# A change to a kernel

A Trainium2 kernel in raw Bass. Each change is traced through the code before it is run; then its result is given, and at the end why.

## The inputs

From the reference program:

~~~python
kernel_name = 'mk_hybrid_d2_jaxref_r8_2b69cc'
~~~

The reference program's inputs, by name, type and shape:

~~~text
L0_attn_a_query: float32 [4, 512, 256]
L0_attn_a_w_q: float32 [256, 2048]
L0_attn_a_b_q: float32 [2048]
L0_attn_a_w_k: float32 [256, 2048]
L0_attn_a_b_k: float32 [2048]
L0_attn_a_w_v: float32 [256, 2048]
L0_attn_a_b_v: float32 [2048]
L0_attn_a_w_o: float32 [2048, 256]
L0_attn_a_b_o: float32 [256]
L0_attn_b_Wq: float32 [256, 256]
L0_attn_b_bq: float32 [256]
L0_attn_b_Wk: float32 [256, 128]
L0_attn_b_bk: float32 [128]
L0_attn_b_Wv: float32 [256, 128]
L0_attn_b_bv: float32 [128]
L0_attn_b_Wo: float32 [256, 256]
L0_attn_b_bo: float32 [256]
L0_attn_b_lq1: float32 [8]
L0_attn_b_lk1: float32 [8]
L0_attn_b_lq2: float32 [8]
L0_attn_b_lk2: float32 [8]
L0_attn_b_g_subln: float32 [16]
L0_ffn_weight: float32 [256, 256]
L0_ffn_bias: float32 [256]
L0_ffn_ln_gamma: float32 [256]
L0_ffn_ln_beta: float32 [256]
L1_attn_a_Wq: float32 [256, 256]
L1_attn_a_Wk: float32 [256, 256]
L1_attn_a_Wv: float32 [256, 256]
L1_attn_a_Wo: float32 [256, 256]
L1_attn_a_splat_positions: float32 [16, 8, 16]
L1_attn_a_splat_directions: float32 [16, 8, 16]
L1_attn_a_splat_log_scales: float32 [16, 8]
L1_attn_a_splat_log_amplitudes: float32 [16, 8]
L1_attn_a_directional_strength: float32 []
L1_attn_a_position_sensitivity: float32 []
L1_attn_a_gsa_strength: float32 []
L1_attn_b_Wq: float32 [256, 256]
L1_attn_b_Wk: float32 [256, 256]
L1_attn_b_Wv: float32 [256, 256]
L1_attn_b_Wo: float32 [256, 256]
L1_ffn_gate_weight: float32 [64, 256]
L1_ffn_inv_mapping: int32 [8, 8]
L1_ffn_mask_up_W: float32 [8, 256, 8]
L1_ffn_gate_W: float32 [8, 176, 256]
L1_ffn_gate_qa: float32 [8, 8, 8, 256]
L1_ffn_gate_qb: float32 [8, 8, 176, 8]
L1_ffn_gate_scale: float32 [8, 176]
L1_ffn_up_W: float32 [8, 176, 256]
L1_ffn_up_qa: float32 [8, 8, 8, 256]
L1_ffn_up_qb: float32 [8, 8, 176, 8]
L1_ffn_up_scale: float32 [8, 176]
L1_ffn_down_W: float32 [8, 256, 176]
L1_ffn_down_qa: float32 [8, 8, 8, 176]
L1_ffn_down_qb: float32 [8, 8, 256, 8]
L1_ffn_down_scale: float32 [8, 256]
L1_ffn_sh_gate_W: float32 [352, 256]
L1_ffn_sh_up_W: float32 [352, 256]
L1_ffn_sh_down_W: float32 [256, 352]
~~~

## The kernel

This version passes the check below. Parts that the changes do not touch are left out, as marked.

~~~python
from contextlib import ExitStack
import numpy as np
import concourse.bass as bass
from concourse import mybir
F32 = mybir.dt.float32
BF16 = mybir.dt.bfloat16
I32 = mybir.dt.int32
ACT = mybir.ActivationFunctionType
ALU = mybir.AluOpType
AX = mybir.AxisListType
B, T, D = 4, 512, 256
P = 128
NT = T // P
KD = D // P
# ... lines 15 to 23 left out
H1, DH1 = 16, 16
STRIP = 32
HG = P // STRIP
NG = H1 // HG
class Counter:
    def __init__(self, ctx, nc, name):
        self.sem = ctx.enter_context(nc.semaphore(name))
# ... lines 31 to 35 left out
    def at(self, turn, n):
        return turn * self.per + (self.base + n)
    def end(self, turns):
        self.base += self.per * turns
class Chain:
    PER = 64
    def __init__(self, c, name):
        self.counter = c.counter(name, 0)
        self.n = 0
        self.now = 0
    def link(self, eng, ins):
        ins.then_inc(self.counter.sem, 1)
        self.n += 1
        eng.wait_ge(self.counter.sem, self.counter.at(self.now, self.n))
    def begin_loop(self, eng):
        self.counter.base += self.n
        self.counter.per = self.PER
# ... lines 53 to 57 left out
    def end(self, turns):
        self.counter.end(turns)
# ... lines 60 to 65 left out
        sb = self.sb
# ... lines 67 to 80 left out
        self.bank = ctx.enter_context(nc.psum_tensor("bank", [P, 8, 512], F32))
    def sb(self, name, shape, dt=F32, ctx=None):
        self.uses[name] = self.uses.get(name, 0) + 1
        if self.uses[name] > 1:
            name = f"{name}_{self.uses[name]}"
        return (ctx or self.ctx).enter_context(self.nc.sbuf_tensor(name, shape, dt))
    def counter(self, name, per, credit=0):
        if name not in self.signals:
            self.signals[name] = Counter(self.ctx, self.nc, name)
        self.signals[name].begin(per, credit)
        return self.signals[name]
    def x_cols(self, b, start, n):
        return self.x[:, bass.ds(b * TURN + start, n)]
def build_constants(c, x_dram):
# ... lines 95 to 98 left out
    with nc.Block() as block:
        @block.sync
        def _(sp):
# ... lines 102 to 105 left out
        def _(dve):
# ... lines 107 to 110 left out
        def _(pool):
# ... lines 112 to 123 left out
class Norm:
# ... lines 125 to 133 left out
    def vector(self, dve, turn, source, out, round=0):
# ... lines 135 to 164 left out
    def end(self):
        for s in (self.stats_done, self.moments_done, self.var_ready, self.rstd_ready,
                  self.xn_ready, self.xT_filled, self.xT_ready):
            s.end(B)
def build_ffn(c, w_dram, bias_dram, affine_dram):
    nc = c.nc
    norm = Norm(c, rounds=2)
    loaded = [c.counter(f"ffn_loaded{i}", 16) for i in range(3)]
# ... lines 173 to 181 left out
    with ExitStack() as ctx:
# ... lines 183 to 191 left out
        def _(sp):
# ... lines 193 to 196 left out
        def _(dve):
# ... lines 198 to 228 left out
        def _(pool):
# ... lines 230 to 233 left out
        def _(pe):
# ... lines 235 to 254 left out
        def _(act):
# ... lines 256 to 262 left out
def build_big_attention(c, w_dram, wo_dram, bo_dram):
    nc = c.nc
    scale = float(1.0 / np.sqrt(np.float32(DH0)))
# ... lines 266 to 285 left out
    with ExitStack() as ctx:
        w = c.sb("big_w", [P, 2, PACK0], ctx=ctx)
        wo = c.sb("big_wo", [P, 2, D], ctx=ctx)
# ... lines 289 to 314 left out
        def _(sp):
# ... lines 316 to 329 left out
        def _(pe):
            def project(slot, part):
                def cols(k):
                    return w[:, slot, k * QKV0 + part * DH0:k * QKV0 + (part + 1) * DH0]
                if part < 2:
                    for k in range(KD):
                        last = nc.tensor.matmul(c.bank[:, (QV, K)[part], :], cols(k), c.xnT[:, k, :],
                                                start=(k == 0), stop=(k == KD - 1))
                else:
                    for t in range(NT):
                        for k in range(KD):
                            last = nc.tensor.matmul(c.bank[:, QV, t * P:(t + 1) * P],
                                                    c.xnT[:, k, t * P:(t + 1) * P], cols(k),
                                                    start=(k == 0), stop=(k == KD - 1))
                last.then_inc(proj_filled.sem, 1)
# ... lines 345 to 358 left out
            def values(u, slot):
# ... lines 360 to 414 left out
            def end(b):
                u = b * H0 + (H0 - 1)
                transposes(u, NT - 1)
                values(u, 1)
                add_head(u, b * pairs + (pairs - 1), 1, True)
# ... lines 420 to 422 left out
        def _(act):
            def copy_q(u, slot):
                act.wait_ge(bq_ready.sem, bq_ready.at(u, 1))
                act.wait_ge(proj_filled.sem, proj_filled.at(u, 1))
                nc.scalar.activation(qT[:, slot, :], c.bank[:, QV, :], ACT.Identity,
                                     bias=bq_scaled[:, slot:slot + 1], scale=scale).then_inc(qk_ready.sem, 1)
# ... lines 429 to 443 left out
            def copy_o(u, slot):
                act.wait_ge(ot_filled.sem, ot_filled.at(u, 1))
                nc.scalar.copy(oT[:, slot, :], c.bank[:, OTB, :]).then_inc(ot_ready.sem, 1)
# ... lines 447 to 461 left out
        def _(dve):
            def scale_bias(g, slot, u):
                dve.wait_ge(w_loaded[slot].sem, w_loaded[slot].at(g, 16))
                nc.vector.tensor_scalar_mul(bq_scaled[:, slot:slot + 1], w[:, slot, KD * QKV0:KD * QKV0 + 1],
                                            scale).then_inc(bq_ready.sem, 1)
            def copy_v(u, slot):
                dve.wait_ge(proj_filled.sem, proj_filled.at(u, 3))
                bias = w[:, slot, KD * QKV0 + 2:PACK0].rearrange("p (a n) -> p a n", a=1)
                nc.vector.tensor_tensor(v[:, slot, :, :], c.bank[:, QV, :].rearrange("p (t n) -> p t n", t=NT),
                                        bias.broadcast_to([P, NT, DH0]), ALU.add).then_inc(v_ready.sem, 1)
            def maximum(u, slot, i):
                dve.wait_ge(s_filled.sem, s_filled.at(u, i + 1))
                nc.vector.tensor_reduce(neg_max[:, slot, i:i + 1], c.bank[:, S0 + i % 2, 0:(i + 1) * P],
                                        axis=AX.X, op=ALU.max, negate=True).then_inc(max_ready.sem, 1)
# ... lines 476 to 509 left out
            def end(b):
                copy_pT(b * H0 + (H0 - 1), 1, NT - 1)
                dve.wait_ge(head_added.sem, head_added.at(b * H0, H0))
                for half in range(2):
                    xs = c.x_cols(b, half * 512, 512)
                    nc.vector.tensor_tensor(xs, xs, c.bank[:, Y0 + half, :], ALU.add)
# ... lines 516 to 518 left out
        def _(pool):
# ... lines 520 to 529 left out
def build_small_attention(c, kind, ins):
    nc = c.nc
    two = kind != "rope"
    QH = ins[f"{kind}_wq"].shape[-1]
    KH = ins[f"{kind}_wk"].shape[-1]
    VH = ins[f"{kind}_wv"].shape[-1]
# ... lines 536 to 540 left out
    wide = lambda n: [0, 1] if n == D else [0]
    plan = [("q", i) for i in wide(QH)] + [("k", i) for i in wide(KH)] + [("v", i) for i in wide(VH)]
    stacks_of = lambda what: [(f"{what} stack", h) for h in range(H1)]
    if kind == "rope":
        plan += stacks_of("q") + stacks_of("k")
# ... lines 546 to 553 stand in the diff
        if what.endswith("stack"):
            return "vector" if (part % 4 == 3 if what == "q stack" else part % 2) else "scalar"
        if what == "v":
            return "vector" if kind == "differential" else "scalar"
        return "scalar" if kind == "splat" and what in ("q", "k") else "vector"
    owner = [owner_of(s) for s in range(len(plan))]
    def bank_of(s):
        return 4 + s % 4
    def drains_up_to(s, eng):
        return sum(1 for o in owner[:s + 1] if o == eng)
# ... lines 564 to 580 stand in the diff
    inv_ready = c.counter("small_inv_ready", 2 * cells)
    kappa_ready = c.counter("small_kappa_ready", 1)
    weight_ready = c.counter("small_weight_ready", cells)
# ... lines 584 to 591 left out
    group_done = c.counter("small_group_done", NG if kind == "differential" else 0)
    square_ready = c.counter("small_square_ready", NG)
    rms_ready = c.counter("small_rms_ready", NG * NT)
# ... lines 595 to 606 stand in the diff
        pT = sb("pT", [P, 2, HG, NT, T])
        ROWS = NT * H1 * DH1
        arena = [pT[:, i // HG, i % HG, :, :].rearrange("p a b -> p (a b)") for i in range(2 * HG)]
        def in_arena(i, half, d=DH1):
            flat = arena[i][:, half * ROWS:half * ROWS + NT * H1 * d]
            return flat.rearrange("p (t h d) -> p t h d", t=NT, d=d)
        q_rows, k_rows = in_arena(0, 0), in_arena(0, 1, dk)
# ... lines 614 to 630 left out
        if kind == "differential":
            square = sb("square", [P, NT, HG, DH1])
            mean_sq = sb("mean_sq", [P, NT, HG])
            rms = sb("rms", [P, NT, HG])
        if two:
# ... lines 636 to 649 stand in the diff
        at_row = {"q": q_rows, "k": k_rows}
        def head_of(n):
            return n // group_cells, n // NT % HG, n % NT
# ... lines 653 to 659 stand in the diff
            def wait_drained(b, steps):
                for e in ("scalar", "vector"):
                    mine = [s for s in steps if owner[s] == e]
# ... lines 663 to 669 stand in the diff
                    at = (t % per_bank) * n
                    for k in range(KD):
                        last = nc.tensor.matmul(c.bank[:, bank_of(s), at:at + n], c.xnT[:, k, t * P:(t + 1) * P],
                                                w[:, k, :], start=(k == 0), stop=(k == KD - 1))
                return last
            def make_stack(s, what, h):
                at = PAD if what == "k" else 0
                for t in range(NT):
# ... lines 678 to 690 stand in the diff
                        pe.wait_ge(copied[e].sem, copied[e].at(b, copier[:last + 1].count(e)))
            def fill(b, s):
                what, part = plan[s]
                source = what.split()[0]
# ... lines 695 to 708 stand in the diff
                    for m in range(1 + two):
                        pe.wait_ge(exp_done[m].sem, exp_done[m].at(b, n - 1))
                width = (i + 1) * P
# ... lines 712 to 731 left out
            def values(b, g, key_tile):
# ... lines 733 to 748 left out
                last.then_inc(or_filled.sem, 1)
            for n in loads:
                if n in ("wq", "wk", "wv", "wo", "bo"):
# ... lines 752 to 758 stand in the diff
                pe.wait_ge(norm.xT_ready.sem, norm.xT_ready.at(b, KD))
                for s in range(len(plan)):
                    fill(b, s).then_inc(rows_filled.sem, 1)
                for e in ("scalar", "vector"):
                    pe.wait_ge(drained[e].sem, drained[e].at(b, drained[e].per))
# ... lines 764 to 791 left out
        def copy_pT(eng, b, n):
# ... lines 793 to 796 left out
            if copier[n] == "scalar":
                nc.scalar.copy(out, bank).then_inc(copied["scalar"].sem, 1)
# ... lines 799 to 801 left out
        def _(act):
            def drain(b, s):
                what, part = plan[s]
                act.wait_ge(rows_filled.sem, rows_filled.at(b, s + 1))
# ... lines 806 to 817 stand in the diff
                    act.wait_ge(max_ready[m].sem, max_ready[m].at(b, n + 1))
                    nc.scalar.activation(probs[m][:, n % 3, 0:width], c.bank[:, 2 * m + n % 2, 0:width], ACT.Exp,
                                         bias=neg_max[m][:, n:n + 1],
                                         accum_out=total[m][:, n:n + 1]).then_inc(exp_done[m].sem, 1)
            if kind == "differential":
                act.wait_ge(sums_ready.sem, sums_ready.at(0, 1))
                nc.scalar.activation(small[:, 2:4], small[:, 0:2], ACT.Exp).then_inc(setup_exp.sem, 1)
            if kind == "splat":
                act.wait_ge(loaded["logs"].sem, loaded["logs"].at(0, 16))
                act.wait_ge(loaded["scal"].sem, loaded["scal"].at(0, 16))
                logs = held["logs"]
                nc.scalar.activation(logs[:, 0, :], logs[:, 0, :], ACT.Exp, scale=-2.0)
                nc.scalar.activation(logs[:, 1, :], logs[:, 1, :], ACT.Exp)
                nc.scalar.activation(small[:, 0:1], held["scal"][:, 2:3], ACT.Exp, scale=-1.0)
                act.wait_ge(sums_ready.sem, sums_ready.at(0, 1))
                nc.scalar.activation(inv_norm[:, :], inv_norm[:, :], ACT.Sqrt).then_inc(setup_exp.sem, 1)
# ... lines 834 to 844 stand in the diff
                    if n < cells:
                        exponentials(b, n)
# ... lines 847 to 849 left out
                    if g >= 0 and n % group_cells == STRIPS_AT:
                        act.wait_ge(ov_filled.sem, ov_filled.at(b, g + 1))
                        nc.scalar.copy(ovT[:, :], c.bank[:, OV, :]).then_inc(ov_ready.sem, 1)
                for k in range(KD):
                    act.wait_ge(ot_filled.sem, ot_filled.at(b, k + 1))
                    nc.scalar.copy(attnT[:, k, :], c.bank[:, 4 + k, :]).then_inc(ot_ready.sem, 1)
        @block.vector
        def _(dve):
            link = lambda ins: chain.link(dve, ins)
            def setup_differential():
                for n in ("bq", "bk", "bv", "lam", "gsub"):
                    dve.wait_ge(loaded[n].sem, loaded[n].at(0, 16))
# ... lines 862 to 865 left out
                nc.vector.reduce_sum(small[:, 1:2], lam[:, 2, :], axis=AX.X).then_inc(sums_ready.sem, 1)
# ... lines 867 to 871 left out
            def setup_splat():
                for n in ("pos", "dir"):
                    dve.wait_ge(loaded[n].sem, loaded[n].at(0, 16))
                by_splat = work.rearrange("p (s d) -> p s d", d=DH1)
                link(nc.vector.tensor_tensor(work, raw_pos, raw_pos, ALU.mult))
                link(nc.vector.reduce_sum(half_p2[:, :], by_splat, axis=AX.X))
                link(nc.vector.tensor_scalar_mul(half_p2[:, :], half_p2[:, :], 0.5))
                link(nc.vector.tensor_tensor(work, raw_pos, raw_dir, ALU.mult))
                link(nc.vector.reduce_sum(p_dir[:, :], by_splat, axis=AX.X))
                link(nc.vector.tensor_tensor(work, raw_dir, raw_dir, ALU.mult))
# ... lines 882 to 905 stand in the diff
                link(nc.vector.reciprocal(small[:, 2:3], small[:, 1:2]))
                link(nc.vector.tensor_scalar(small[:, 3:4], small[:, 2:3], 0.15, 0.03, ALU.mult, ALU.min))
                link(nc.vector.tensor_scalar(small[:, 4:5], small[:, 3:4], -1.0, 1.0, ALU.mult, ALU.add))
                link(nc.vector.reciprocal(small[:, 6:7], small[:, 4:5]))
                link(nc.vector.tensor_tensor(small[:, 5:6], small[:, 6:7], small[:, 3:4], ALU.mult))
            def drain_biased(what, part, bank):
                rows = {"q": q_rows, "k": k_rows, "v": v_rows}[what]
# ... lines 913 to 922 left out
            def drain_rotated(b, what, part, bank):
                rows = {"q": q_rows, "k": k_rows}[what]
# ... lines 925 to 927 left out
                if before:
                    dve.wait_ge(drained["vector"].sem, drained["vector"].at(b, before))
# ... lines 930 to 937 left out
                    last = nc.vector.tensor_tensor(turned[1][:, t, :, 8:16], sub(odd), sub(wide(cos)), ALU.mult)
                link(last)
# ... lines 940 to 975 stand in the diff
                if splits.index(what):
                    dve.wait_ge(split_ready.sem, split_ready.at(b, splits.index(what)))
                source = source.rearrange("p t h d -> p (t h) d")
                compact = lambda a: a[:, 0:NT * H1 * d].rearrange("p (u d) -> p u d", d=d)
                left, (high, middle, low) = compact(rest), map(compact, part_of)
                link(nc.vector.tensor_copy(high, source))
                link(nc.vector.tensor_tensor(left, source, high, ALU.subtract))
                link(nc.vector.tensor_copy(middle, left))
                link(nc.vector.tensor_tensor(low, left, middle, ALU.subtract))
                at = PAD if side == "k" else 0
                places = parts[side][:, :, :, at:at + P].rearrange("p t h (c d) -> p (t h) c d", d=DH1)
                for i, part in enumerate((high, middle, low)):
                    for place in [n for n in range(8) if (n % 3 if side == "k" else n // 3) == i]:
                        last = nc.vector.tensor_copy(places[:, :, place, 0:d], part)
                last.then_inc(split_ready.sem, 1)
            def drain(b, s):
                what, part = plan[s]
                dve.wait_ge(rows_filled.sem, rows_filled.at(b, s + 1))
# ... lines 994 to 1001 stand in the diff
                dve.wait_ge(s_filled[m].sem, s_filled[m].at(b, n + 1))
                nc.vector.tensor_reduce(neg_max[m][:, n:n + 1], c.bank[:, 2 * m + n % 2, 0:(n % NT + 1) * P],
                                        axis=AX.X, op=ALU.max, negate=True).then_inc(max_ready[m].sem, 1)
            def mix(b, n):
                dve.wait_ge(weight_ready.sem, weight_ready.at(b, n + 1))
                p0, p1 = (probs[m][:, n % 3, 0:(n % NT + 1) * P] for m in range(2))
                nc.vector.scalar_tensor_tensor(p0, p1, weight[:, n:n + 1], p0, ALU.mult, ALU.add).then_inc(p_ready.sem, 1)
            def attn_of(g):
                return attn[:, :, g * HG * DH1:(g + 1) * HG * DH1].rearrange("p t (h d) -> p t h d", d=DH1)
            def finish_group(b, g):
# ... lines 1012 to 1017 left out
                rows = c.bank[:, OR, :].rearrange("p (t h d) -> p t h d", t=NT, d=STRIP)[:, :, :, 0:DH1]
                scale = row_inv[:, :].rearrange("p (h t a) -> p t h a", t=NT, a=1).broadcast_to([P, NT, HG, DH1])
                nc.vector.tensor_tensor(out, rows, scale, ALU.mult).then_inc(or_read.sem, 1)
# ... lines 1021 to 1025 left out
                nc.vector.tensor_scalar(mean_sq[:, :, :], mean_sq[:, :, :], 1.0 / DH1, RMS_EPS,
                                        ALU.mult, ALU.add).then_inc(square_ready.sem, 1)
# ... lines 1028 to 1031 left out
            def apply_rms(b, g):
                out = attn_of(g)
                dve.wait_ge(rms_ready.sem, rms_ready.at(b, NT * (g + 1)))
                nc.vector.tensor_tensor(out, out, rms[:, :, :].rearrange("p t (h a) -> p t h a", a=1)
                                        .broadcast_to([P, NT, HG, DH1]), ALU.mult).then_inc(group_done.sem, 1)
# ... lines 1037 to 1043 left out
            else:
                for n in ("cos", "sin"):
                    dve.wait_ge(loaded[n].sem, loaded[n].at(0, 16))
# ... lines 1047 to 1049 left out
            with dve.Fori(0, B) as b:
                chain.turn(b)
                norm.vector(dve, b, lambda t: c.x_cols(b, t * D, D), lambda t: c.xn[:, t, :])
                for s in range(len(plan)):
# ... lines 1054 to 1065 stand in the diff
                        maximum(b, n, 0)
                    if two and n < cells:
                        maximum(b, n, 1)
# ... lines 1069 to 1077 left out
                for half in range(2):
                    dve.wait_ge(y_filled.sem, y_filled.at(b, half + 1))
# ... lines 1080 to 1084 left out
        def _(pool):
# ... lines 1086 to 1106 left out
    norm.end()
    chain.end(B)
    for s in (*loaded.values(), zeroed):
# ... lines 1110 to 1116 stand in the diff
        setup_exp.end(1)
    if kind == "splat":
        for s in (args_ready, features):
            s.end(B)
    if kind == "differential":
# ... lines 1122 to 1126 left out
    for s in (rows_filled, *drained.values(), s_filled[0], max_ready[0], exp_done[0], t_filled, *copied.values(),
              ov_filled, ov_ready, or_filled, or_read, group_done, ot_filled, ot_ready, y_filled):
        s.end(B)
E_ALL, F, K, R, TOPK = 64, 8, 8, 8, 6
I = 176
# ... lines 1132 to 1139 left out
def build_moe(c, ins):
# ... lines 1141 to 1144 left out
    loaded = {n: c.counter(f"moe_loaded_{i}", 16) for i, n in enumerate(("gate", "map"))}
# ... lines 1146 to 1165 left out
    with ExitStack() as ctx:
        sb = lambda name, shape, dt=F32: c.sb(f"moe_{name}", shape, dt, ctx=ctx)
# ... lines 1168 to 1172 left out
        index = sb("index", [E_ALL, 1], I32)
# ... lines 1174 to 1195 left out
        def cols(slot, name, rows=P, start=0, n=None):
# ... lines 1197 to 1201 left out
        def _(sp):
            sp.dma_start(gate[:, :, :], ins["moe_gate"]).then_inc(loaded["gate"].sem, 16)
            sp.dma_start(mapping[:, :], ins["moe_map"]).then_inc(loaded["map"].sem, 16)
            for slot in range(2):
                sp.dma_start(w[:, slot, :], ins["moe_w"][slot]).then_inc(w_loaded[slot].sem, 16)
# ... lines 1207 to 1214 left out
        def _(pool):
            nc.gpsimd.iota(index[:, :], pattern=[[0, 1]], base=0, channel_multiplier=1).then_inc(index_ready.sem, 1)
# ... lines 1217 to 1219 left out
        def _(pe):
# ... lines 1221 to 1369 left out
        def _(act):
# ... lines 1371 to 1378 left out
            def experts(turn, routed):
# ... lines 1380 to 1384 left out
                for u in range(-1, units + 1):
# ... lines 1386 to 1396 left out
                    if 0 <= u < units:
# ... lines 1398 to 1400 left out
                        nc.scalar.copy(hT_tail[:, u % 2, :], c.bank[0:TAIL, HB + 1, :]).then_inc(sig["hT_ready"].sem, 1)
# ... lines 1402 to 1405 left out
        def _(dve):
            link = lambda ins: chain.link(dve, ins)
            wide = lambda a, n: a.rearrange("p (u a) -> p u a", a=1).broadcast_to([a.shape[0], a.shape[1], n])
            def route(b):
# ... lines 1410 to 1417 left out
                nc.vector.tensor_tensor(scores, logits, wide(row[:, 0:NT], E_ALL), ALU.subtract).then_inc(arg_ready.sem, 1)
# ... lines 1419 to 1432 left out
                nc.vector.tensor_tensor(dense[:, :, :], scores, rest[:, :, 0:E_ALL], ALU.subtract).then_inc(dense_ready.sem, 1)
                dve.wait_ge(flat_filled.sem, flat_filled.at(b, 1))
                flat = c.bank[:, 2, 0:NT * E_ALL]
# ... lines 1436 to 1442 left out
                nc.vector.tensor_tensor(by_expert(all_dense), by_expert(all_dense), wide(row2[:, :], K),
                                        ALU.subtract).then_inc(arg_ready.sem, 1)
# ... lines 1445 to 1456 left out
            def experts(turn, routed):
# ... lines 1458 to 1475 left out
                def weigh(u):
                    wait("a_filled", u)
                    nc.vector.tensor_tensor(aw[:, :, :].rearrange("p t (k r) -> p t k r", k=K),
                                            c.bank[:, AB, :].rearrange("p (t k r) -> p t k r", t=NT, k=K),
                                            routing(u).broadcast_to([P, NT, K, 2 * R]), ALU.mult).then_inc(sig["aw_ready"].sem, 1)
                def weigh_down(u):
                    wait("a2_filled", u)
                    nc.vector.tensor_tensor(inner[:, u % 2, :, 0:KR].rearrange("p t (k r) -> p t k r", k=K),
                                            c.bank[:, AB, 0:NT * KR].rearrange("p (t k r) -> p t k r", t=NT, k=K),
                                            routing(u).broadcast_to([P, NT, K, R]), ALU.mult).then_inc(sig["aw2_ready"].sem, 1)
                def multiply(u, t):
# ... lines 1487 to 1489 left out
                    if routed:
                        by = share[:, b * NT + t, bass.ds(turn * 2 + slot, 1)]
                        ins = nc.vector.scalar_tensor_tensor(h, up, by, silu[:, t, :], ALU.mult, ALU.mult)
                    else:
                        ins = nc.vector.tensor_tensor(h, up, silu[:, t, :], ALU.mult)
                    ins.then_inc(sig["h_ready"].sem, 1)
# ... lines 1496 to 1528 left out
            dve.wait_ge(loaded["map"].sem, loaded["map"].at(0, 16))
# ... lines 1530 to 1555 left out
def build_store(c, out_dram):
    stored = c.counter("stored", 16)
    with c.nc.Block() as block:
        @block.sync
        def _(sp):
# ... lines 1561 to 1578 left out
def rows(w):
    return w.reshape(-1, P, w.shape[-1]).transpose(1, 0, 2)
def put(pack, name, v, row=0, col=0):
    at = AT[name][0] + col
    pack[row:row + v.shape[0], at:at + v.shape[1]] = v
def lay_out(a):
# ... lines 1585 to 1607 left out
    pos, direction = a["L1_attn_a_splat_positions"], a["L1_attn_a_splat_directions"]
    g["splat_pos"] = spread(pos.reshape(-1))
    g["splat_dir"] = spread(direction.reshape(-1))
    g["splat_logs"] = spread(np.stack([a["L1_attn_a_splat_log_scales"].reshape(-1),
# ... lines 1612 to 1622 stand in the diff
        table = f(angles).astype(np.float32).reshape(NT, P, DH1 // 2).transpose(1, 0, 2)
        g[f"rope_{n}"] = np.stack([table * np.float32(0.25), table], axis=1)
    m = {n[len("L1_ffn_"):]: v for n, v in a.items() if n.startswith("L1_ffn_")}
    g["moe_gate"] = rows(m["gate_weight"].T)
    g["moe_map"] = np.broadcast_to(m["inv_mapping"].reshape(1, -1), (E_ALL, E_ALL))
# ... lines 1628 to 1645 left out
    for i in range(2):
        f, part = F + i, slice(i * I, (i + 1) * I)
# ... lines 1648 to 1653 left out
def kernel(**inputs):
# ... lines 1655 to 1658 left out
    ins = {k: nc.dram_tensor(f"in_{k}", v.shape, mybir.dt.from_np(v.dtype), kind="ExternalInput").ap()
# ... lines 1660 to 1664 left out
~~~

## The check

Each version is built for the chip and then run in the instruction-level simulator with its race detector on. The run must end, and the outputs must be finite and agree with the reference within bounds. A version can fail by a data race, a semaphore race, a deadlock, NaN or inf, wrong values, a read of memory that it has not written, or a refusal by the build. The simulator fills memory that was never written with NaN and refuses most reads of bytes that still belong to an earlier tile.

## Change 1, to the kernel above

~~~diff
--- before.py
+++ after.py
@@ -546,8 +546,8 @@
     elif kind == "differential":
         plan += stacks_of("q") + stacks_of("k") + stacks_of("k2")
     else:
-        plan += stacks_of("q") + [("qf", 0), ("qf", 1)] + stacks_of("k") + [("kf", 0), ("kf", 1)]
-        plan += stacks_of("qf") + stacks_of("kf")
+        plan += [("qf", 0), ("qf", 1), ("kf", 0), ("kf", 1)]
+        plan += stacks_of("q") + stacks_of("k") + stacks_of("qf") + stacks_of("kf")
     splits = ("q", "k", "qf", "kf") if kind == "splat" else ("q", "k")
     def owner_of(s):
         what, part = plan[s]
@@ -564,17 +564,18 @@
     rows_filled = c.counter("rows_filled", len(plan))
     drained = {e: c.counter(f"rows_drained_{e}", drains_up_to(len(plan), e)) for e in ("scalar", "vector")}
     loads = {"differential": ("wq", "wk", "wv", "wo", "bq", "bk", "bv", "bo", "lam", "gsub"),
-             "splat": ("wq", "wk", "wv", "wo", "pos", "dir", "logs", "blocks", "masks", "scal"),
+             "splat": ("wq", "wk", "wv", "wo", "pos", "dir", "logs", "blocks", "wq_out", "wk_out", "scal"),
              "rope": ("wq", "wk", "wv", "wo", "cos", "sin")}[kind]
     loaded = {n: c.counter(f"small_loaded_{i}", 16) for i, n in enumerate(loads)}
     zeroed = c.counter("small_zeroed", 2)
     chain = Chain(c, "small_chain")
     split_ready = c.counter("small_split_ready", len(splits))
-    blocks_ready = c.counter("small_blocks_ready", 1)
+    feature_w_filled = c.counter("small_feature_w_filled", 1)
+    feature_w_ready = c.counter("small_feature_w_ready", 1)
     sums_ready = c.counter("small_sums_ready", 1)
     setup_exp = c.counter("small_setup_exp", 1)
-    args_ready = c.counter("small_args_ready", 2)
-    features = c.counter("small_features", 2)
+    args_ready = c.counter("small_args_ready", 1)
+    features = c.counter("small_features", 1)
     s_filled = [c.counter(f"small_s{m}_filled", cells) for m in range(2)]
     max_ready = [c.counter(f"small_max{m}_ready", cells) for m in range(2)]
     exp_done = [c.counter(f"small_exp{m}_done", cells) for m in range(2)]
@@ -595,12 +596,11 @@
     ot_filled = c.counter("small_ot_filled", KD)
     ot_ready = c.counter("small_ot_ready", KD)
     y_filled = c.counter("small_y_filled", 2)
-    HALVED = ("q stack", "k stack") if kind == "splat" else ()
     OV, OR = 6, 7
     VALUES_AT, STRIPS_AT, ROWS_AT, FINISH_AT, RMS_AT, AFTER = 3, 7, 8, 9, 14, 15
     with ExitStack() as ctx:
         sb = lambda name, shape, dt=F32: c.sb(f"{kind}_{name}", shape, dt, ctx=ctx)
-        held = {n: sb(n, list(ins[f"{kind}_{n}"].shape)) for n in loads if n not in ("pos", "dir")}
+        held = {n: sb(n, list(ins[f"{kind}_{n}"].shape)) for n in loads if n not in ("pos", "dir", "wq_out", "wk_out")}
         v_rows = sb("v_rows", [P, NT, VH // DH1, STRIP])
         ops = ("q", "k", "k2") if kind == "differential" else splits
         stack = {n: sb(f"{n}_stack", [P, H1, T], BF16) for n in ops}
@@ -636,14 +636,14 @@
             small = sb("small", [P, 8])
         if kind == "splat":
             half_p2, inv_norm, p_dir = (sb(n, [P, P]) for n in ("half_p2", "inv_norm", "p_dir"))
-            half_q2 = sb("half_q2", [P, NT * H1])
-            qf_rows, kf_rows = in_arena(2, 0), in_arena(2, 1)
-            features_at = arena[3][:, 0:ROWS].rearrange("p (i t h n) -> p i t h n", i=2, t=NT, n=8)
+            half_q2 = sb("half_q2", [P, 2 * NT * H1])
+            feature_rows = arena[2].rearrange("p (s t h d) -> p s t h d", s=2, t=NT, d=DH1)
+            features_at = arena[3].rearrange("p (i s t h n) -> p i s t h n", i=2, s=2, t=NT, n=8)
             gauss, tilt = features_at[:, 0], features_at[:, 1]
-            block_parts = sb("block_parts", [P, 2, H1, 16], BF16)
-            block_steps = arena[6][:, 0:5 * D].rearrange("p (i n) -> p i n", i=5)
-            square = arena[3][:, ROWS:2 * ROWS].rearrange("p (t d) -> p t d", d=DH1)
+            feature_w = sb("feature_w", [P, 2, KD, D])
+            square = arena[7]
             raw_pos, raw_dir, work = arena[4], arena[5], arena[7]
+            w_out = {f"w{n}_out": arena[i][:, 0:KD * D].rearrange("p (a b) -> p a b", a=KD) for i, n in enumerate("qk")}
         if kind == "rope":
             turned = [sb(f"turned{i}", [P, 2, H1, DH1]) for i in range(2)]
         block = ctx.enter_context(nc.Block())
@@ -653,7 +653,10 @@
         @block.sync
         def _(sp):
             for n in loads:
-                target = {"pos": lambda: raw_pos, "dir": lambda: raw_dir}.get(n, lambda: held[n][:])()
+                if n in ("pos", "dir"):
+                    target = raw_pos if n == "pos" else raw_dir
+                else:
+                    target = w_out[n] if n in ("wq_out", "wk_out") else held[n][:]
                 sp.dma_start(target, ins[f"{kind}_{n}"]).then_inc(loaded[n].sem, 16)
         @block.tensor
         def _(pe):
@@ -663,7 +666,7 @@
                     if mine:
                         pe.wait_ge(drained[e].sem, drained[e].at(b, drains_up_to(max(mine), e)))
             def project(s, what, part):
-                w = held[f"w{what}"]
+                w = feature_w[:, "qk".index(what[0])] if what in ("qf", "kf") else held[f"w{what}"]
                 n = w.shape[-1]
                 per_bank = 512 // n
                 for t in range(part * per_bank, (part + 1) * per_bank):
@@ -678,13 +681,17 @@
                     last = nc.tensor.matmul(c.bank[:, bank_of(s), t * P:(t + 1) * P], parts[what[0]][:, t, h, at:at + P],
                                             c.ident_bf[:, :], start=True, stop=True)
                 return last
-            def splat_products(s, side, part):
-                for t in (2 * part, 2 * part + 1):
-                    for h in range(H1):
-                        at = (t % 2) * D + h * 16
-                        last = nc.tensor.matmul(c.bank[:, bank_of(s), at:at + 16], stack[side][:, h, t * P:(t + 1) * P],
-                                                block_parts[:, "qk".index(side), h, :], start=True, stop=True)
-                return last
+            def make_feature_weights():
+                for n in ("wq_out", "wk_out", "blocks"):
+                    pe.wait_ge(loaded[n].sem, loaded[n].at(0, 16))
+                for side in range(2):
+                    for k in range(KD):
+                        for half in range(KD):
+                            at = k * D + half * P
+                            last = nc.tensor.matmul(c.bank[:, side, at:at + P],
+                                                    w_out["wq_out" if side == 0 else "wk_out"][:, half, k * P:(k + 1) * P],
+                                                    held["blocks"][:, half, :], start=True, stop=True)
+                last.then_inc(feature_w_filled.sem, 1)
             def wait_copied(b, first, last):
                 for e in ("scalar", "vector"):
                     if e in copier[first:last + 1]:
@@ -695,14 +702,10 @@
                 needs = [s - 4] if s >= 4 else []
                 if what.endswith("stack") and part == 0 and source in splits:
                     pe.wait_ge(split_ready.sem, split_ready.at(b, splits.index(source) + 1))
-                if what in ("qf", "kf") and part == 0:
-                    needs += [plan.index((f"{what[0]} stack", h)) for h in range(H1)]
                 wait_drained(b, needs)
-                if what in ("q", "k", "v"):
-                    return project(s, what, part)
                 if what.endswith("stack"):
                     return make_stack(s, source, part)
-                return splat_products(s, what[0], part)
+                return project(s, what, part)
             def scores(b, n):
                 g, j, i = head_of(n)
                 if n >= 2:
@@ -752,7 +755,8 @@
                     pe.wait_ge(loaded[n].sem, loaded[n].at(0, 16))
             pe.wait_ge(zeroed.sem, zeroed.at(0, zeroed.per))
             if kind == "splat":
-                pe.wait_ge(blocks_ready.sem, blocks_ready.at(0, 1))
+                make_feature_weights()
+                pe.wait_ge(feature_w_ready.sem, feature_w_ready.at(0, 1))
             with pe.Fori(0, B) as b:
                 pe.wait_ge(norm.xn_ready.sem, norm.xn_ready.at(b, NT))
                 norm.tensor(pe, (0, 1))
@@ -806,12 +810,13 @@
                 bank = c.bank[:, bank_of(s), :]
                 if what.endswith("stack"):
                     out = stack[what.split()[0]][:, part, :]
-                    if what in HALVED:
-                        return nc.scalar.activation(out, bank, ACT.Copy, scale=0.5)
                     return nc.scalar.copy(out, bank)
                 rows = {"q": q_rows, "k": k_rows, "v": v_rows}[what]
-                return nc.scalar.copy(rows[:, 2 * part:2 * part + 2, :, 0:DH1],
-                                      bank.rearrange("p (t h d) -> p t h d", t=2, d=DH1))
+                out = rows[:, 2 * part:2 * part + 2, :, 0:DH1]
+                source = bank.rearrange("p (t h d) -> p t h d", t=2, d=DH1)
+                if kind == "splat" and what != "v":
+                    return nc.scalar.mul(out, source, 0.5)
+                return nc.scalar.copy(out, source)
             def exponentials(b, n):
                 width = (n % NT + 1) * P
                 for m in range(1 + two):
@@ -834,11 +839,10 @@
             with act.Fori(0, B) as b:
                 norm.scalar(act, b, (0, 1))
                 for s in range(len(plan)):
-                    if plan[s] in (("qf", 1), ("kf", 1)):
-                        f = 0 if plan[s][0] == "qf" else 1
-                        act.wait_ge(args_ready.sem, args_ready.at(b, f + 1))
-                        nc.scalar.activation(gauss[:, :, :, :], gauss[:, :, :, :], ACT.Exp)
-                        nc.scalar.activation(tilt[:, :, :, :], tilt[:, :, :, :], ACT.Tanh).then_inc(features.sem, 1)
+                    if plan[s] == ("kf", 1):
+                        act.wait_ge(args_ready.sem, args_ready.at(b, 1))
+                        nc.scalar.activation(gauss[:, :, :, :, :], gauss[:, :, :, :, :], ACT.Exp)
+                        nc.scalar.activation(tilt[:, :, :, :, :], tilt[:, :, :, :, :], ACT.Tanh).then_inc(features.sem, 1)
                     if owner[s] == "scalar":
                         drain(b, s).then_inc(drained["scalar"].sem, 1)
                 for n in range(cells + AFTER):
@@ -882,24 +886,10 @@
                 nc.vector.reduce_sum(inv_norm[:, :], by_splat, axis=AX.X).then_inc(sums_ready.sem, 1)
                 dve.wait_ge(setup_exp.sem, setup_exp.at(0, 1))
                 link(nc.vector.tensor_scalar_add(inv_norm[:, :], inv_norm[:, :], 1e-8))
-                for n in ("blocks", "masks"):
-                    dve.wait_ge(loaded[n].sem, loaded[n].at(0, 16))
-                whole, masks = held["blocks"], held["masks"]
-                rounded, left, rounded2, left2, total_of = (block_steps[:, i, :] for i in range(5))
-                narrow = block_parts[:, :, :, :].rearrange("p s h n -> p s (h n)")
-                link(nc.vector.tensor_copy(narrow[:, 0, :], whole[:, :]))
-                link(nc.vector.tensor_copy(rounded, narrow[:, 0, :]))
-                link(nc.vector.tensor_tensor(left, whole[:, :], rounded, ALU.subtract))
-                link(nc.vector.tensor_copy(narrow[:, 0, :], left))
-                link(nc.vector.tensor_copy(rounded2, narrow[:, 0, :]))
-                link(nc.vector.tensor_tensor(left2, left, rounded2, ALU.subtract))
+                dve.wait_ge(feature_w_filled.sem, feature_w_filled.at(0, 1))
                 for side in range(2):
-                    mask = lambda i: masks[:, 3 * side + i:3 * side + i + 1]
-                    link(nc.vector.tensor_scalar(total_of, rounded, mask(0), None, ALU.mult))
-                    link(nc.vector.scalar_tensor_tensor(total_of, rounded2, mask(1), total_of, ALU.mult, ALU.add))
-                    last = nc.vector.scalar_tensor_tensor(narrow[:, side, :], left2, mask(2), total_of, ALU.mult, ALU.add)
-                    link(last)
-                nc.vector.memset(c.wait_mark[:, :], 0.0).then_inc(blocks_ready.sem, 1)
+                    last = nc.vector.tensor_copy(feature_w[:, side, :, :].rearrange("p a b -> p (a b)"), c.bank[:, side, :])
+                last.then_inc(feature_w_ready.sem, 1)
                 nc.vector.reciprocal(inv_norm[:, :], inv_norm[:, :])
                 nc.vector.tensor_scalar(held["logs"][:, 1, :], held["logs"][:, 1, :], held["scal"][:, 1:2], None, ALU.mult)
                 link(nc.vector.tensor_scalar_add(small[:, 1:2], small[:, 0:1], 1.0))
@@ -940,36 +930,41 @@
                 out = rows[:, 2 * part:2 * part + 2, :, 0:DH1].rearrange("p t h (d e) -> p t h d e", e=2)
                 nc.vector.tensor_tensor(out[:, :, :, :, 0], turned[0][:, :, :, 0:8], turned[1][:, :, :, 0:8], ALU.subtract)
                 return nc.vector.tensor_tensor(out[:, :, :, :, 1], turned[0][:, :, :, 8:16], turned[1][:, :, :, 8:16], ALU.add)
-            def splat_features(b, what, s):
-                rows, feature = {"qf": (q_rows, qf_rows), "kf": (k_rows, kf_rows)}[what]
+            all_rows = lambda a: a.rearrange("p s t h n -> p (s t h) n")
+            per_splat = lambda a: a.rearrange("p (a n) -> p a n", a=1).broadcast_to([P, 2 * NT, H1 * 8])
+            by_tile = lambda a: a.rearrange("p s t h n -> p (s t) (h n)")
+            def squares(b):
+                dve.wait_ge(drained["scalar"].sem, drained["scalar"].at(b, 4))
+                link(nc.vector.tensor_tensor(square, arena[0], arena[0], ALU.mult))
+                link(nc.vector.reduce_sum(half_q2[:, :], square.rearrange("p (u d) -> p u d", d=DH1), axis=AX.X))
+                link(nc.vector.tensor_scalar_mul(half_q2[:, :], half_q2[:, :], 2.0))
+            def take_products(b, s):
+                dve.wait_ge(rows_filled.sem, rows_filled.at(b, s + 1))
+                side, first = "qk".index(plan[s][0][0]), bank_of(s) - 1
+                products = c.bank[:, first:first + 2, :].rearrange("p a (u n) -> p (a u) n", n=16)
+                rows = slice(side * NT * H1, (side + 1) * NT * H1)
+                half = half_q2[:, rows].rearrange("p (u a) -> p u a", a=1).broadcast_to([P, NT * H1, 8])
+                nc.vector.tensor_tensor(all_rows(gauss)[:, rows, :], products[:, :, 0:8], half, ALU.subtract)
+                nc.vector.tensor_copy(all_rows(tilt)[:, rows, :], products[:, :, 8:16]).then_inc(drained["vector"].sem, 2)
+            def arguments(b):
+                dve.wait_ge(drained["vector"].sem, drained["vector"].at(b, 4))
+                link(nc.vector.tensor_tensor(by_tile(gauss), by_tile(gauss), per_splat(half_p2[:, :]), ALU.subtract))
+                link(nc.vector.tensor_tensor(by_tile(tilt), by_tile(tilt), per_splat(p_dir[:, :]), ALU.subtract))
+                nc.vector.tensor_tensor(by_tile(gauss), by_tile(gauss), per_splat(held["logs"][:, 0, :]), ALU.mult)
+                nc.vector.tensor_tensor(by_tile(tilt), by_tile(tilt), per_splat(inv_norm[:, :]),
+                                        ALU.mult).then_inc(args_ready.sem, 1)
+            def make_features(b):
+                near, toward = (feature_rows[:, :, :, :, i * 8:(i + 1) * 8] for i in range(2))
+                dve.wait_ge(features.sem, features.at(b, 1))
+                for t in range(NT):
+                    last = nc.vector.tensor_tensor(near[:, 0, t], gauss[:, 0, t],
+                                                   held["logs"][:, 1, :].rearrange("p (h n) -> p h n", n=8), ALU.mult)
+                link(last)
                 flat = lambda a: a.rearrange("p t h n -> p (t h) n")
-                values = flat(rows)
-                link(nc.vector.tensor_tensor(square, values, values, ALU.mult))
-                link(nc.vector.reduce_sum(half_q2[:, :], square, axis=AX.X))
-                link(nc.vector.tensor_scalar_mul(half_q2[:, :], half_q2[:, :], 0.5))
-                dve.wait_ge(rows_filled.sem, rows_filled.at(b, s + 1))
-                first = bank_of(s) - 1
-                products = c.bank[:, first:first + 2, :].rearrange("p a (u n) -> p (a u) n", n=16)
-                nc.vector.tensor_tensor(flat(gauss), products[:, :, 0:8], half_q2[:, :].rearrange("p (u a) -> p u a", a=1)
-                                        .broadcast_to([P, NT * H1, 8]), ALU.subtract)
-                per_splat = lambda a: a.rearrange("p (a h n) -> p a h n", a=1, n=8).broadcast_to([P, NT, H1, 8])
-                nc.vector.tensor_copy(flat(tilt), products[:, :, 8:16]).then_inc(drained["vector"].sem, 2)
-                dve.wait_ge(drained["vector"].sem, drained["vector"].at(b, drains_up_to(s, "vector")))
-                link(nc.vector.tensor_tensor(gauss[:, :, :, :], gauss[:, :, :, :], per_splat(half_p2[:, :]), ALU.subtract))
-                link(nc.vector.tensor_tensor(tilt[:, :, :, :], tilt[:, :, :, :], per_splat(p_dir[:, :]), ALU.subtract))
-                nc.vector.tensor_tensor(gauss[:, :, :, :], gauss[:, :, :, :], per_splat(held["logs"][:, 0, :]), ALU.mult)
-                nc.vector.tensor_tensor(tilt[:, :, :, :], tilt[:, :, :, :], per_splat(inv_norm[:, :]),
-                                        ALU.mult).then_inc(args_ready.sem, 1)
-                f = 0 if what == "qf" else 1
-                dve.wait_ge(features.sem, features.at(b, f + 1))
-                near, toward = feature[:, :, :, 0:8], feature[:, :, :, 8:16]
-                if what == "qf":
-                    link(nc.vector.tensor_tensor(near, gauss[:, :, :, :], per_splat(held["logs"][:, 1, :]), ALU.mult))
-                    link(nc.vector.scalar_tensor_tensor(flat(toward), flat(near), held["scal"][:, 0:1],
-                                                        flat(tilt), ALU.mult, ALU.mult))
-                else:
-                    nc.vector.tensor_copy(near, gauss[:, :, :, :])
-                    link(nc.vector.tensor_tensor(toward, gauss[:, :, :, :], tilt[:, :, :, :], ALU.mult))
+                nc.vector.scalar_tensor_tensor(flat(toward[:, 0]), flat(near[:, 0]), held["scal"][:, 0:1],
+                                               flat(tilt[:, 0]), ALU.mult, ALU.mult)
+                nc.vector.tensor_copy(flat(near[:, 1]), flat(gauss[:, 1]))
+                link(nc.vector.tensor_tensor(flat(toward[:, 1]), flat(gauss[:, 1]), flat(tilt[:, 1]), ALU.mult))
             def split(b, what, source):
                 side = what[0]
                 d = dk if side == "k" else DH1
@@ -994,8 +989,6 @@
                 bank = c.bank[:, bank_of(s), :]
                 if what.endswith("stack"):
                     out = stack[what.split()[0]][:, part, :]
-                    if what in HALVED:
-                        return nc.vector.tensor_scalar(out, bank, 0.5, None, ALU.mult)
                     return nc.vector.tensor_copy(out, bank)
                 return drain_rotated(b, what, part, bank) if kind == "rope" else drain_biased(what, part, bank)
             def maximum(b, n, m):
@@ -1054,12 +1047,23 @@
                     what, part = plan[s]
                     if what in ("qf", "kf"):
                         if part == 1:
-                            splat_features(b, what, s)
-                            split(b, what, {"qf": qf_rows, "kf": kf_rows}[what])
+                            take_products(b, s)
                     elif owner[s] == "vector":
                         drain(b, s).then_inc(drained["vector"].sem, 1)
-                    if what in ("q", "k") and plan[s + 1][0] != what:
-                        dve.wait_ge(drained[owner[s]].sem, drained[owner[s]].at(b, drains_up_to(s, owner[s])))
+                    if kind == "splat":
+                        if (what, part) == ("v", 1):
+                            squares(b)
+                        if (what, part) == ("kf", 1):
+                            arguments(b)
+                            split(b, "q", q_rows)
+                            make_features(b)
+                            split(b, "k", k_rows)
+                        if what == "q stack" and part == 3:
+                            split(b, "qf", feature_rows[:, 0])
+                        if what == "k stack" and part == 3:
+                            split(b, "kf", feature_rows[:, 1])
+                    elif what in ("q", "k") and plan[s + 1][0] != what:
+                        dve.wait_ge(drained["vector"].sem, drained["vector"].at(b, drains_up_to(s, "vector")))
                         split(b, what, {"q": q_rows, "k": k_rows}[what])
                 for n in range(cells + AFTER):
                     if n < cells:
@@ -1110,7 +1114,8 @@
         s.end(1)
     split_ready.end(B)
     if kind == "splat":
-        blocks_ready.end(1)
+        feature_w_filled.end(1)
+        feature_w_ready.end(1)
     if two:
         kappa_ready.end(1)
         sums_ready.end(1)
@@ -1612,11 +1617,14 @@
                                        a["L1_attn_a_splat_log_amplitudes"].reshape(-1)]))
     g["splat_scal"] = spread(np.stack([a["L1_attn_a_directional_strength"], a["L1_attn_a_position_sensitivity"],
                                        a["L1_attn_a_gsa_strength"]]))
-    blocks = np.concatenate([pos.transpose(2, 0, 1), direction.transpose(2, 0, 1)], axis=2)
-    g["splat_blocks"] = np.tile(blocks.reshape(DH1, D), (8, 1))
-    orders = np.array([[0, 1, 2, 0, 1, 2, 0, 1], [0, 0, 0, 1, 1, 1, 2, 2]])
-    masks = 2.0 * (orders[:, :, None] == np.arange(3)).astype(np.float32)
-    g["splat_masks"] = np.repeat(masks.transpose(1, 0, 2).reshape(8, 6), DH1, axis=0)
+    for n in "qk":
+        g[f"splat_w{n}_out"] = rows(a[f"L1_attn_a_W{n}"])
+    blocks = np.zeros((KD, H1 // KD, DH1, H1 // KD, 16), np.float32)
+    for h in range(H1):
+        half, at = h // (H1 // KD), h % (H1 // KD)
+        blocks[half, at, :, at, 0:8] = pos[h].T
+        blocks[half, at, :, at, 8:16] = direction[h].T
+    g["splat_blocks"] = blocks.reshape(KD, P, P).transpose(1, 0, 2)
     inv_freq = np.float32(10000.0) ** (-np.arange(0, DH1, 2, dtype=np.float32) / np.float32(DH1))
     angles = (np.arange(T, dtype=np.float32)[:, None] * inv_freq[None, :]).astype(np.float32)
     for n, f in (("cos", np.cos), ("sin", np.sin)):
~~~

### Trace

1. The hunks, in order.
- Plan: `qf`/`kf` projections move ahead of all stacks.
- Counters: `masks` becomes `wq_out`, `wk_out`; `blocks_ready` becomes `feature_w_filled`/`feature_w_ready`; `args_ready` and `features` go to 1 per turn.
- Buffers: `half_q2` doubles, `feature_rows` is arena[2], `gauss`/`tilt` arena[3], `square` arena[7], `w_out` arena[0] and [1], `feature_w` is new.
- sync: DMA targets for the new loads.
- PE: `project` takes `feature_w`; `make_feature_weights` writes banks 0 and 1; `fill` loses the wait on all the q/k stacks before `qf`/`kf`.
- ACT: row drains scaled by 0.5; one Exp/Tanh pair per turn.
- DVE: setup copies; `squares`, `take_products`, `arguments`, `make_features`; the `HALVED` drain goes; new places for the four `split` calls.
- End of counters; host `blocks` and `w*_out`.

2. Plan indices for splat, taking width 256 for q, k and v: q 0-1, k 2-3, v 4-5, qf 6-7, kf 8-9, q stack 10-25, k stack 26-41, qf stack 42-57, kf stack 58-73. `bank_of` gives qf banks 6, 7 and kf banks 4, 5. `first = bank_of(s) - 1` gives 6 and 4, so each pair is contiguous. This closes.

3. Does setup order its accesses? PE waits `loaded` for `wq_out`, `wk_out`, `blocks`; each side writes four [128,128] pieces at columns 0, 128, 256, 384 of bank 0 or 1. All are single start/stop groups in disjoint columns, and by the Trainium skill's PSUM page a start clears bits, not data. DVE waits `feature_w_filled`, copies 512 columns per side, and increments `feature_w_ready`, which PE awaits before its loop. Every byte of `feature_w` is written first. Whether the unprinted zeroing touches arena[0] or [1] is in left-out lines.

4. Are the values consistent? Rows hold 0.5q, so 2.0·|0.5q|² = 0.5·|q|². Products come from unscaled projection weights. The dropped 0.5 on the stacks is now in the rows. Block columns run half, head, n, which is head*16+n. Consistent.

5. Shapes. arena size is 4*512 = 2048 elements: 2*4*16*16 = 2048 for `feature_rows`, 2*2*4*16*8 = 2048 for `features_at`, `reduce_sum` 128 groups of 16 into `half_q2` [P,128]. `by_tile` and `per_splat` are both [P,8,128]. All match.

6. Waits in the middle of a turn. `squares` waits scalar drains at 4, which are q0, q1, k0, k1. `take_products` increments vector drains by 2 at s=7 and 2 at s=9; `arguments` waits 4. ACT at s=9 waits `args_ready` 1, then signals `features`; DVE waits that in `make_features` after `split(b, "q")`, which needs nothing from ACT beyond its row drains. No cycle. PE at s=10 needs split count 1 and the drain of s=6: satisfied.

7. Arena reuse over turns: `square` in arena[7] is written after scalar drain 4 of the new turn, which follows `rows_filled` of that turn, hence PE's earlier reads of pT. The skill's TensorE page states that matmuls complete in program order, so this closes.

8. Where do the splits write? In `split`, `side = what[0]`, and `places = parts[side][:, :, :, at:at + P]`, with the copies covering all t and h. So `q` and `qf` share `parts["q"]`, and `k` and `kf` share `parts["k"]`. PE reads it in `make_stack`: `parts[what[0]][:, t, h, at:at + P]`, one head per stack step.

9. Before the change, was `parts["q"]` protected? The removed line `needs += [plan.index((f"{what[0]} stack", h)) for h in range(H1)]` made PE fill `qf` only after all 16 q stacks were drained, and DVE split `qf` only after waiting `rows_filled` for `qf` part 1. That gave the order between PE's reads and the overwrite. This wait is gone.

10. What replaces it? `if what == "q stack" and part == 3: split(b, "qf", feature_rows[:, 0])`. `part` is the head number, 0 to 15. At s=13 DVE's `drain` waited `rows_filled.at(b, 14)`, so DVE knows PE to have completed heads 0 to 3 only. Heads 4 to 15 may still have to be read from `parts["q"]`.

11. Could another wait inside `split` cover it? It waits `split_ready.at(b, 2)`, increments made by DVE's own q and k splits. The four links wait on DVE's own chain. None is a PE signal. Then `tensor_copy(places[:, :, place, 0:d], part)` writes every head.

12. Run PE meanwhile. Fill s=14 (head 4) needs drain of s=10 (scalar); s=15 needs 11 and s=16 needs 12, scalar too; s=17 (head 7) needs 13, the vector drain just issued before the split. Heads 8, 9, 10 need scalar drains of heads 4, 5, 6. So heads 4 to 10 can be transposed with nothing ordering them against the split's writes. Head 11 needs the vector drain of head 7 (7 % 4 == 3), which DVE issues after the split; so heads 11 to 15 read `qf` parts in place of `q`.

13. The same holds on the other side: after `k stack` part 3, `split(b, "kf", feature_rows[:, 1])` overwrites `parts["k"]` while PE may still have k heads 4 to 15 to read. Head 4 needs a scalar drain; head 5 needs the vector drain of head 1, already passed.

14. Other branches: for rope and differential the `elif` waits the vector drains, and their q and k owners are vector. Closed.

15. Weighing: setup, shapes and counts hold. The early splits overwrite operands that PE is still reading; no semaphore orders PE's reads of q heads 4 to 10 against the `qf` split, and later heads would read the wrong rows on every schedule. With a race detector watching, the unordered read and write in the first turn should be met before any comparison of outputs. The forecast is a data race on `parts["q"]`, with wrong values second.

Verdict before the run: it fails with a data race (chance of passing: 4 in 100).

### Result

The version failed with a data race.

~~~text
RaceCondition: Single-core race (core 0)
WRITE(splat_pT) without proper synchronization with prior op READ(splat_pT) which is PE instruction #5643, but this WRITE is only synchronized with PE instructions through #5642.
Prior Instruction I-5477 :  PE Matmult wait:S[rows_drained_scalar]>=R[PE_tmp_5474] out=[dt.float32@bank_set+3072:[[4096, 128], [1, 128]]] in=[dt.bfloat16@ident_bf_set:[[128, 128], [1, 128]], dt.bfloat16@splat_pT_set+16896:[[32768, 128], [1, 128]]] start_tensor_calc=True stop_tensor_calc=True tile_size=(128, 128) tile_position=(0, 0) 
Current Instruction I-7860 : DVE TensorCopy wait:S[small_chain]>=R[DVE_tmp_7857] out=[dt.bfloat16@splat_pT_set+16384:[[32768, 128], [128, 64], [1, 16]]] in=[dt.bfloat16@splat_pT_set+6144:[[32768, 128], [1, 1024]]] 
~~~

## Trying a fix

Steps 10 to 13 found it: DVE I-7860 writes `splat_pT_set+16384`, which covers the +16896 that PE I-5477 reads for head 4. The repair needs a `rows_filled` wait through head 15; its vector drain supplies it, so both feature splits move there.

~~~diff
--- before.py
+++ after.py
@@ -1059,7 +1059,7 @@
                             make_features(b)
                             split(b, "k", k_rows)
-                        if what == "q stack" and part == 3:
+                        if what == "q stack" and part == H1 - 1:
                             split(b, "qf", feature_rows[:, 0])
-                        if what == "k stack" and part == 3:
+                        if what == "k stack" and part == H1 - 1:
                             split(b, "kf", feature_rows[:, 1])
                     elif what in ("q", "k") and plan[s + 1][0] != what:
~~~

Head 15 belongs to the vector owner on both sides, so its drain waits for counts 26 and 42, after PE's last reads of the old parts. PE needs split counts 3 and 4 only at s=42 and s=58, so no cycle appears. No counter total changes. The remaining risk is arena overlap in the left-out places of `rest` and `part_of`, since the k split now follows `make_features`. Chance of passing: 85 in 100.

The patched version passed the check.

The pass confirms that the order through head 15 is enough in the simulator; the patched version was not run on a chip. It cures the fault: each feature split follows the `rows_filled` wait for the last head of its side. It gives up the overlap of each split with the stacks of later heads of its own side. The k-side line was mended in the same try, so no run tested it alone.

## Why change 1 failed

The rule: a write needs order after every earlier read of its bytes. `split` rewrites `parts["q"]` for all heads, while `part` is a single head number. The earlier plan put all 16 q stacks before `qf`, so its `rows_filled` wait covered those reads. The Trainium skill says that engines synchronize only through semaphores; a chip would be harmed, since PE's head 11 waits for a DVE drain queued after the split (not run).

The trace in hindsight. The forecast was right. Steps 10 to 12 decided it: the drain at s=13 covers heads 0 to 3, and head 4 is the first read without order. Step 9 credits the removed `needs` line with part of the old order. That line waited for the drains into `stack`, which `splat_products` read; for `parts["q"]` the `rows_filled` wait gave the order while `qf` stood after the q stacks in the plan, and it was lost when `qf` moved ahead of them. Step 3 rested on left-out lines for the zeroing, and step 7 covers PE's reads of arena[7] without following the other engines. The result settles neither directly, but the patched version keeps those lines. The second fault of step 13, on the k side, was in the failing version and was not reported; the patched version moves that split to `part == H1 - 1` as well.

To carry over. When a change reorders the steps that a wait counts or moves a rewrite of a shared operand buffer, count which loop steps the writer has waited for and list every later step that still reads the old contents; the rewrite needs some order after each of those reads.
